# Embedding lookups, pairwise dot products and a three-layer top network

A Trainium2 kernel in raw Bass, and a series of changes to it. Each change is traced through the code, then its result is given.

The kernel handles 512 samples as four tiles of 128. Lookups in the hot tables, and those in table 25 for the last two tiles, are one-hot matmuls against three bfloat16 parts of each table, and the other lookups are gathered or copied row by row into `rows` and turned by tensor-engine transposes. The list `fills` numbers the fills of the PSUM banks used for lookups and turns: the tensor engine counts fills in `turned`, and scalar and vector count emptied banks in `turn_read`. For each tile, small matmuls on `XT` form the pair products, scalar and vector move them into `PAIRS`, and vector adds the few pairs it computes itself. Three dense layers follow, with semaphores ordering every hand-over between engines and DMA queues.

## The inputs

The reference program's inputs, by name, type and shape:

~~~text
r_dense_x: float32 [512, 128]
ids: int32 [512, 26]
tbl_0: float32 [125000, 128]
tbl_1: float32 [1000, 128]
tbl_2: float32 [1250, 128]
tbl_3: float32 [1250, 128]
tbl_4: float32 [1250, 128]
tbl_5: float32 [1000, 128]
tbl_6: float32 [1250, 128]
tbl_7: float32 [1000, 128]
tbl_8: float32 [1250, 128]
tbl_9: float32 [1000, 128]
tbl_10: float32 [12500, 128]
tbl_11: float32 [12500, 128]
tbl_12: float32 [1000, 128]
tbl_13: float32 [12500, 128]
tbl_14: float32 [1250, 128]
tbl_15: float32 [1250, 128]
tbl_16: float32 [12500, 128]
tbl_17: float32 [12500, 128]
tbl_18: float32 [1000, 128]
tbl_19: float32 [1250, 128]
tbl_20: float32 [12500, 128]
tbl_21: float32 [1250, 128]
tbl_22: float32 [12500, 128]
tbl_23: float32 [12500, 128]
tbl_24: float32 [1000, 128]
tbl_25: float32 [1000, 128]
W_top1: float32 [479, 512]
b_top1: float32 [512]
W_top2: float32 [512, 256]
b_top2: float32 [256]
W_top3: float32 [256, 1]
~~~

## The kernel

This version passes the check below.

~~~python
from contextlib import ExitStack
import concourse.bass as bass
from concourse import mybir
F32 = mybir.dt.float32
F16 = mybir.dt.float16
BF16 = mybir.dt.bfloat16
U32 = mybir.dt.uint32
I32 = mybir.dt.int32
I16 = mybir.dt.int16
ALU = mybir.AluOpType
ACT = mybir.ActivationFunctionType
P = 128
BATCH = 512
D = 128
TILES = BATCH // P
NTAB = 26
NVEC = NTAB + 1
SLOTS = 32
FIRST = 7
FEW = [(a, g) for g in range(FIRST) for a in range(g)]
QUAD = 4
NCOL = NVEC - FIRST
PART_COLS = NCOL // 4
BATCH_AT = [0, 48, 96, P]
BATCHES = len(BATCH_AT) - 1
SPARE = SLOTS - NVEC
FEW_PER_CHUNK = 4 * SPARE
FEW_CHUNKS = -(-len(FEW) // FEW_PER_CHUNK)
FEW_COLS = (FEW_CHUNKS - 1) * P + SLOTS
FEW_PARTS = 3
FEW_GO = len(FEW) // FEW_PARTS
ALONE = 3
assert len(FEW) == FEW_PARTS * FEW_GO and FEW_CHUNKS == 2 and len(FEW) - FEW_PER_CHUNK <= SPARE
GRAM_ROWS = SLOTS * (QUAD - 1) + NVEC
H1, H2 = 512, 256
HC1 = H1 // P
BANK = 512
WARM_UP = 8
RING = 3
HOT = [1, 5, 7, 9, 12, 18, 24]
HOT_ROWS = 1000
HOT_PARTS = 125
CHUNKS = HOT_ROWS // HOT_PARTS
PADDED_ROWS = P * CHUNKS
COLD = [f for f in range(NTAB) if f not in HOT]
GROUP_SIZES = [3, 4, 4, 4, 2, 1, 1]
LATE_HOT = 25
ROW_GROUP = 5
IDS_A_LOAD = 32
ROWS_FIRST = 64
LATE_TILE = 2
SLOT_FIELD = [NTAB] + COLD + HOT
LOOKUPS = HOT + [LATE_HOT]
assert COLD[-1] == LATE_HOT
TURNED = 1 + len(COLD)
GROUPS = [list(range(1 + sum(GROUP_SIZES[:g]), 1 + sum(GROUP_SIZES[:g + 1]))) for g in range(len(GROUP_SIZES))]
assert GROUPS[-1] == [TURNED - 1] and GROUPS[ROW_GROUP] == [TURNED - 2]
NG = len(GROUPS)
def groups_of(t):
    return NG if t < LATE_TILE else NG - 1
FEW_AFTER = 2
TURNS_AFTER = [[[1], [2, 3], [4, 5], [6]], [[1, 2], [3, 4], [5], []], [[1, 2], [3], [5], [4]]]
ORDER = [None, range(NG), range(NG - 1), [0] + [g for after in TURNS_AFTER[2] for g in after]]
EARLY_TURNS = [[], [0], [1], [2, 3], [4, 5, 6], []]
def build(nc, x, x_t, ids, row_ids, hot_ids_in, hot_tables, tables, w1_pairs, w1_dense, b1, w2, b2, w3, out):
    n_hot = len(HOT)
    n_look = len(LOOKUPS)
    assert all(t.shape[0] == PADDED_ROWS for t in hot_tables)
    with ExitStack() as ctx:
        def sb(name, shape, dt):
            return ctx.enter_context(nc.sbuf_tensor(name, shape, dt))
        def psum(name, shape, dt=F32):
            return ctx.enter_context(nc.psum_tensor(name, shape, dt))
        def sem(name):
            return ctx.enter_context(nc.semaphore(name))
        idx = sb("idx", [P, TILES, NTAB], U32)
        rows = sb("rows", [P, TILES, TURNED, D], F32)
        ident = sb("ident", [P, P], F32)
        XT = sb("XT", [P, BATCH, SLOTS], F32)
        denseT = sb("denseT", [P, BATCH], F32)
        few = sb("few", [P, TILES, FEW_COLS], F32)
        few_prod = sb("few_prod", [P, 2, D], F32)
        PAIRS = sb("PAIRS", [P, PART_COLS, BATCH], F32)
        W1P = sb("W1P", [P, PART_COLS, H1], F32)
        W1D = sb("W1D", [P, H1], F32)
        W2 = sb("W2", [P, HC1, H2], F32)
        W3 = sb("W3", [P, H2], F32)
        B1 = sb("B1", [P, HC1], F32)
        B2 = sb("B2", [P, H2], F32)
        h1 = sb("h1", [P, HC1, P], F32)
        h2 = sb("h2", [P, H2], F32)
        h2_prod = sb("h2_prod", [P, H2], F32)
        y = sb("y", [P, TILES], F32)
        hot_tab = [sb(f"hot_tab{i}", [P, CHUNKS * D], F32) for i in range(RING)]
        hot_rest = [sb(f"hot_rest{i}", [P, CHUNKS * D], F32) for i in range(2)]
        hot_low = [sb(f"hot_low{i}", [P, CHUNKS * D], BF16) for i in range(2)]
        hot_ids = sb("hot_ids", [P, n_look, BATCH], I16)
        onehot = [sb(f"onehot{i}", [P, CHUNKS, BATCH], BF16) for i in range(2)]
        first_row_i = sb("first_row_i", [P, 1], I32)
        first_row = sb("first_row", [P, 1], F32)
        turn_ps = [psum(f"turn_ps{i}", [P, BANK]) for i in range(2)]
        gram_ps = psum("gram_ps", [P, 4, BANK])
        h1_ps = psum("h1_ps", [P, HC1, P])
        h2_ps = psum("h2_ps", [P, BANK])
        idx_in = sem("idx_in")
        dense_in = sem("dense_in")
        dense_t_in = sem("dense_t_in")
        dense_placed = sem("dense_placed")
        w1_in = sem("w1_in")
        w2_in = sem("w2_in")
        bias_in = sem("bias_in")
        w3_in = sem("w3_in")
        hot_in = [sem(f"hot_in{i}") for i in range(RING)]
        ids_first_in = sem("ids_first_in")
        ids_next_in = sem("ids_next_in")
        ids_rest_in = sem("ids_rest_in")
        rows_fetched = sem("rows_fetched")
        gathered = [sem(f"gathered{g}") for g in range(NG)]
        ident_zero = sem("ident_zero")
        ident_ready = sem("ident_ready")
        iota_ready = sem("iota_ready")
        first_row_ready = sem("first_row_ready")
        padding_clear = sem("padding_clear")
        few_cleared = sem("few_cleared")
        rest_ready = sem("rest_ready")
        low_ready = sem("low_ready")
        onehot_ready = sem("onehot_ready")
        turned = sem("turned")
        turn_read = {"act": sem("turn_read_act"), "dve": sem("turn_read_dve")}
        gram_ready = sem("gram_ready")
        few_step = sem("few_step")
        pairs_zero = sem("pairs_zero")
        pairs_act = sem("pairs_act")
        pairs_dve = sem("pairs_dve")
        h1_sum = sem("h1_sum")
        h1_ready = sem("h1_ready")
        h2_sum = sem("h2_sum")
        h2_biased = sem("h2_biased")
        h1_ready_dve = sem("h1_ready_dve")
        y_ready = sem("y_ready")
        stored = sem("stored")
        block = ctx.enter_context(nc.Block())
        last_hot = ("hot", n_hot - 1, 1, TILES)
        late_hot = ("hot", n_hot, LATE_TILE, TILES)
        fills = []
        for n in range(n_hot - 1):
            fills += [("hot", n, 0, TILES)] + [("turn", 0, g) for g in EARLY_TURNS[n]]
        fills.append(("hot", n_hot - 1, 0, 1))
        n_first = len(fills)
        fills.append(("turn", 1, 0))
        for t in range(TILES):
            fills.append(("few", t))
            if t == 0:
                fills.append(last_hot)
            if t < TILES - 1:
                fills += [("turn", t + 1, g) for g in ORDER[t + 1] if t or g]
            if t == LATE_TILE - 1:
                fills.append(late_hot)
        fill_no = {item: i for i, item in enumerate(fills)}
        reader = ["act" if i < n_first or item in (last_hot, late_hot) or (item[0] == "turn" and item[2] % 2 == 0) else "dve"
                  for i, item in enumerate(fills)]
        few_bank = {t: turn_ps[fill_no[("few", t)] % 2] for t in range(TILES)}
        other_bank = turn_ps[1 - fill_no[("few", TILES - 1)] % 2]
        def fill_bank(i):
            early = [turn_ps[0][:], turn_ps[1][:], gram_ps[:, 0, :], gram_ps[:, 1, :]]
            return early[i % 4] if i < n_first else turn_ps[i % 2][:]
        def bank_before(i):
            if i < n_first:
                return i - 4
            return max([j for j in range(n_first) if j % 4 == i % 2], default=-1) if i - 2 < n_first else i - 2
        def wait_emptied(eng, upto):
            for who in ("act", "dve"):
                count = reader[:upto + 1].count(who)
                if count:
                    eng.wait_ge(turn_read[who], count)
        def fills_for_tile(t):
            return max(i for i, item in enumerate(fills)
                       if (item[2] <= t < item[3] if item[0] == "hot" else item[0] == "turn" and item[1] == t))
        def hot_done(n):
            return max(i for i, item in enumerate(fills) if item[:2] == ("hot", n)) + 1
        def gather_count(g):
            return len(GROUPS[g])
        def load_hot(eng, n):
            if n >= RING:
                eng.wait_ge(turned, hot_done(n - RING))
            eng.dma_start(hot_tab[n % RING][:], hot_tables[n].rearrange("(p c) d -> p (c d)", c=CHUNKS)) \
                .then_inc(hot_in[n % RING], 16)
        @block.sync
        def _(sp):
            def fetch_rows(lo, hi):
                s = GROUPS[ROW_GROUP][0]
                table = tables[SLOT_FIELD[s]]
                for a in range(lo, hi, IDS_A_LOAD):
                    _, picked = nc.values_load_multi_w_load_instructions(
                        row_ids[0:1, a:a + IDS_A_LOAD], engines=[mybir.EngineType.SP], min_val=0,
                        max_val=table.shape[0] - 1,
                        skip_runtime_bounds_check_because="the lookup's ids are rows of their table by definition")
                    for k, row in enumerate(picked):
                        sp.dma_start(rows[a + k:a + k + 1, TILES - 1, s, :], table[bass.ds(row, 1), :]) \
                            .then_inc(rows_fetched, 16)
            load_hot(sp, 0)
            sp.dma_start(hot_ids[:, 1:3, :], hot_ids_in[:, 1:3, :]).then_inc(ids_next_in, 16)
            load_hot(sp, 1)
            sp.dma_start(rows[:, :, 0, :], x.rearrange("(p t) d -> p t d", t=TILES)).then_inc(dense_in, 16)
            sp.dma_start(hot_ids[:, 3:n_look, :], hot_ids_in[:, 3:n_look, :]).then_inc(ids_rest_in, 16)
            sp.dma_start(denseT[:], x_t).then_inc(dense_t_in, 16)
            load_hot(sp, 2)
            fetch_rows(0, ROWS_FIRST)
            sp.dma_start(W1P[:], w1_pairs).then_inc(w1_in, 16)
            sp.dma_start(W1D[:], w1_dense).then_inc(w1_in, 16)
            sp.dma_start(B1[:], b1).then_inc(bias_in, 16)
            sp.dma_start(B2[:], b2).then_inc(w3_in, 16)
            sp.dma_start(W2[:], w2.rearrange("(c p) n -> p c n", p=P)).then_inc(w2_in, 16)
            sp.dma_start(W3[:], w3).then_inc(w3_in, 16)
            fetch_rows(ROWS_FIRST, P)
            sp.wait_ge(y_ready, TILES)
            sp.dma_start(out.rearrange("(p t) o -> p (t o)", t=TILES), y[:]).then_inc(stored, 16)
            sp.wait_ge(stored, 16)
        @block.gpsimd
        def _(pool):
            pool.wait_ge(ident_zero, 1)
            pool.affine_select(out=ident[:], in_=ident[:], compare_op=ALU.not_equal, fill=1.0, base=0,
                               pattern=[[-1, P]], channel_multiplier=1).then_inc(ident_ready, 1)
            pool.iota(first_row_i[:], pattern=[[1, 1]], base=0, channel_multiplier=-CHUNKS).then_inc(iota_ready, 1)
            nc.gpsimd.memset(few[:], 0.0).then_inc(few_cleared, 1)
            pool.wait_ge(idx_in, 16)
            for t in range(TILES):
                for g in range(groups_of(t)):
                    if t == TILES - 1 and g == ROW_GROUP:
                        continue
                    if t:
                        pool.wait_ge(gathered[g], 16 * gather_count(g) * t)
                    for s in GROUPS[g]:
                        f = SLOT_FIELD[s]
                        pool.indirect_dma_start(
                            rows[:, t, s, :], None, tables[f],
                            bass.IndirectOffsetOnAxis(ap=idx[:, t, f:f + 1], axis=0)) \
                            .then_inc(gathered[g], 16)
        def empty_bank(eng, copy, i):
            eng.wait_ge(turned, i + 1)
            ps = fill_bank(i)
            item = fills[i]
            if item[0] == "hot":
                _, n, a, b = item
                slot = TURNED + n if n < n_hot else TURNED - 1
                copy(XT[:, a * P:b * P, slot], ps[:, 0:(b - a) * P]).then_inc(turn_read[reader[i]], 1)
                return
            _, t, g = item
            s0, n = GROUPS[g][0], len(GROUPS[g])
            here = slice(t * P, (t + 1) * P)
            copy(XT[:, here, s0:s0 + n],
                 ps[:, 0:n * P].rearrange("d (f s) -> d s f", f=n)).then_inc(turn_read[reader[i]], 1)
        def h1_out(t, n):
            if t == TILES - 1:
                return [h1_ps[:, 0, :], gram_ps[:, 2, 0:P], other_bank[:, 0:P], few_bank[t][:, 0:P]][n]
            return h1_ps[:, n, :]
        def move_pairs(eng, copy, t, i, quads, done):
            eng.wait_ge(gram_ready, BATCHES * t + i + 1)
            fours = (BATCH_AT[i + 1] - BATCH_AT[i]) // (2 * QUAD)
            banks = gram_ps[:, 2 * (i % 2):2 * (i % 2) + 2, 0:fours * QUAD * NCOL]
            b0, b1 = t * P + BATCH_AT[i], t * P + BATCH_AT[i + 1]
            for j in quads:
                for s in range(4):
                    cols = slice(j * NCOL + s * PART_COLS, j * NCOL + (s + 1) * PART_COLS)
                    src = banks[32 * j:32 * j + NVEC].rearrange("a k (q n) -> a k q n", q=fours)[:, :, :, cols]
                    dst = PAIRS[32 * s:32 * s + NVEC, :, b0:b1] \
                        .rearrange("a n (k q j) -> a k q j n", q=fours, j=QUAD)[:, :, :, j, :]
                    last = copy(dst, src)
            last.then_inc(done, 1)
        @block.scalar
        def _(act):
            def copy(dst, src):
                return nc.scalar.copy(dst, src)
            def relu1(t, n):
                nc.scalar.activation(h1[:, n, :], h1_out(t, n), ACT.Relu,
                                     bias=B1[:, n:n + 1]).then_inc(h1_ready, 1)
            def zero_pairs(a, b):
                zeros = few[:, 0:1, 0:P].broadcast_to([P, b - a, P])
                for c in range(TILES):
                    cols = slice(c * P, (c + 1) * P)
                    last = nc.scalar.activation(PAIRS[:, a:b, cols], zeros, ACT.Identity)
                last.then_inc(pairs_zero, 1)
            act.dma_start(idx[:], ids).then_inc(idx_in, 16)
            act.dma_start(hot_ids[:, 0, :], hot_ids_in[:, 0, :]).then_inc(ids_first_in, 16)
            act.wait_ge(few_cleared, 1)
            zero_pairs(0, PART_COLS // 2)
            zero_pairs(PART_COLS // 2, PART_COLS)
            nc.scalar.activation(XT[:, :, NVEC:SLOTS], few[:, 0:1, 0:SPARE].broadcast_to([P, BATCH, SPARE]),
                                 ACT.Identity).then_inc(padding_clear, 1)
            act.wait_ge(dense_t_in, 16)
            copy(XT[:, :, 0], denseT[:]).then_inc(dense_placed, 1)
            for i in range(n_first):
                empty_bank(act, copy, i)
                if fills[i][0] == "hot" and RING <= fills[i][1] + RING < n_look:
                    load_hot(act, fills[i][1] + RING)
            def first_layer(t):
                if t == 0:
                    act.wait_ge(bias_in, 16)
                act.wait_ge(h1_sum, t + 1)
                for n in range(HC1):
                    relu1(t, n)
            empty_bank(act, copy, fill_no[("turn", 1, 0)])
            for t in range(TILES):
                for i in range(BATCHES):
                    move_pairs(act, copy, t, i, (0, 1), pairs_act)
                if t == 0:
                    empty_bank(act, copy, fill_no[last_hot])
                if t == TILES - 1:
                    break
                for g in range(0 if t else 2, groups_of(t + 1), 2):
                    empty_bank(act, copy, fill_no[("turn", t + 1, g)])
                if t == LATE_TILE - 1:
                    empty_bank(act, copy, fill_no[late_hot])
                first_layer(t)
            for n in (0, 2):
                act.wait_ge(h1_sum, t + n + 1)
                relu1(t, n)
        @block.vector
        def _(dve):
            def copy(dst, src):
                return nc.vector.tensor_copy(dst, src)
            def few_pairs(t, part):
                if part == 0:
                    dve.wait_ge(few_cleared, 1)
                    if t == 0:
                        dve.wait_ge(pairs_zero, 2)
                    dve.wait_ge(dense_in, 16)
                for g in range(NG):
                    if GROUPS[g][0] < FIRST:
                        dve.wait_ge(gathered[g], 16 * gather_count(g) * (t + 1))
                for i in range(part * FEW_GO, (part + 1) * FEW_GO):
                    a, g = FEW[i]
                    step = len(FEW) * t + i
                    if step and step % ALONE == 0:
                        dve.wait_ge(few_step, step)
                    elif step >= 2:
                        dve.wait_ge(few_step, step - 1)
                    col = few_place(i)[1] * P + few_place(i)[0]
                    nc.vector.tensor_tensor_reduce(
                        out=few_prod[:, step % 2, :], in0=rows[:, t, a, :], in1=rows[:, t, g, :], scale=1.0,
                        scalar=0.0, op0=ALU.mult, op1=ALU.add,
                        accum_out=few[:, t, col:col + 1]).then_inc(few_step, 1)
            def add_few(t):
                here = slice(t * P, (t + 1) * P)
                dve.wait_ge(pairs_act, BATCHES * (t + 1))
                dve.wait_ge(pairs_dve, BATCHES * (t + 1))
                dve.wait_ge(turned, fill_no[("few", t)] + 1)
                nc.vector.tensor_tensor(PAIRS[:, 0, here], PAIRS[:, 0, here], few_bank[t][:, 0:P], ALU.add)
                nc.vector.tensor_tensor(PAIRS[0:SLOTS, 1, here], PAIRS[0:SLOTS, 1, here],
                                        few_bank[t][0:SLOTS, P:2 * P], ALU.add).then_inc(turn_read["dve"], 1)
            def relu_dve(t, n):
                dve.wait_ge(h1_sum, t + n + 1)
                nc.vector.tensor_scalar(h1[:, n, :], h1_out(t, n), B1[:, n:n + 1], 0.0,
                                        ALU.add, ALU.max).then_inc(h1_ready_dve, 1)
            def finish(t):
                dve.wait_ge(h2_sum, t + 1)
                if t:
                    dve.wait_ge(y_ready, t)
                else:
                    dve.wait_ge(w3_in, 32)
                nc.vector.tensor_tensor(h2[:], h2_ps[:, 0:H2], B2[:], ALU.add).then_inc(h2_biased, 1)
                dve.wait_ge(h2_biased, t + 1)
                nc.vector.scalar_tensor_tensor(h2_prod[:], h2[:], 0.0, W3[:], ALU.max, ALU.mult,
                                               accum_out=y[:, t:t + 1]).then_inc(y_ready, 1)
            nc.vector.memset(ident[:], 0.0).then_inc(ident_zero, 1)
            dve.wait_ge(iota_ready, 1)
            copy(first_row[:], first_row_i[:]).then_inc(first_row_ready, 1)
            def prepare_table(n, samples):
                b = n % 2
                part = slice(0, HOT_PARTS)
                tab = hot_tab[n % RING][part, :]
                if n >= 2:
                    dve.wait_ge(turned, hot_done(n - 2))
                dve.wait_ge([ids_first_in, ids_next_in, ids_next_in, ids_rest_in][min(n, 3)], 16)
                for k in range(CHUNKS):
                    nc.vector.tensor_scalar(onehot[b][part, k, samples], hot_ids[part, n, samples],
                                            first_row[part, 0:1], float(k),
                                            ALU.add, ALU.is_equal).then_inc(onehot_ready, 1)
                dve.wait_ge(hot_in[n % RING], 16 * (n // RING + 1))
                high = tab.bitcast(BF16)[:, 1::2]
                nc.vector.tensor_tensor(hot_rest[b][part, :], tab, high, ALU.subtract).then_inc(rest_ready, 1)
                dve.wait_ge(rest_ready, n + 1)
                mid = hot_rest[b][part, :].bitcast(BF16)[:, 1::2]
                nc.vector.tensor_tensor(hot_low[b][part, :], hot_rest[b][part, :], mid,
                                        ALU.subtract).then_inc(low_ready, 1)
            dve.wait_ge(first_row_ready, 1)
            for n in range(n_hot):
                prepare_table(n, slice(0, BATCH))
            for part in range(FEW_PARTS):
                few_pairs(0, part)
            for t in range(TILES):
                for i in range(BATCHES):
                    move_pairs(dve, copy, t, i, (2, 3), pairs_dve)
                add_few(t)
                if t:
                    finish(t - 1)
                if t == TILES - 1:
                    break
                for part in range(FEW_PARTS):
                    few_pairs(t + 1, part)
                    empty_bank(dve, copy, fill_no[("turn", t + 1, 2 * part + 1)])
                if t == LATE_TILE - 2:
                    prepare_table(n_hot, slice(LATE_TILE * P, BATCH))
            dve.wait_ge(bias_in, 16)
            relu_dve(t, 1)
            relu_dve(t, 3)
            finish(t)
        @block.tensor
        def _(pe):
            pe.wait_ge(ident_ready, 1)
            for _ in range(WARM_UP):
                nc.tensor.matmul(h2_ps[:, 0:P], ident[:], ident[:], start=True, stop=True)
            def bank_free(i):
                if bank_before(i) >= 0:
                    wait_emptied(pe, bank_before(i))
            def fill(item):
                i = fill_no[item]
                ps = fill_bank(i)
                bank_free(i)
                if item[0] == "hot":
                    _, n, lo, hi = item
                    b = n % 2
                    ps = ps[:, 0:(hi - lo) * P]
                    part = slice(0, HOT_PARTS)
                    words = [hot_tab[n % RING][part, :].bitcast(BF16), hot_rest[b][part, :].bitcast(BF16)]
                    pe.wait_ge(hot_in[n % RING], 16 * (n // RING + 1))
                    for which in range(3):
                        if which == 1:
                            pe.wait_ge(rest_ready, n + 1)
                        if which == 2:
                            pe.wait_ge(low_ready, n + 1)
                        for k in range(CHUNKS):
                            if which == 0:
                                pe.wait_ge(onehot_ready, CHUNKS * n + k + 1)
                            if which < 2:
                                w = words[which][:, 2 * k * D + 1:2 * (k + 1) * D:2]
                            else:
                                w = hot_low[b][part, k * D:(k + 1) * D]
                            last = nc.tensor.matmul(ps, w, onehot[b][part, k, lo * P:hi * P],
                                                    start=(which == 0 and k == 0), stop=(which == 2 and k == CHUNKS - 1))
                    last.then_inc(turned, 1)
                    return
                _, t, g = item
                if t == TILES - 1 and g == ROW_GROUP:
                    pe.wait_ge(rows_fetched, 16 * P)
                else:
                    pe.wait_ge(gathered[g], 16 * gather_count(g) * (t + 1))
                for k, s in enumerate(GROUPS[g]):
                    last = nc.tensor.transpose(ps[:, k * P:(k + 1) * P], rows[:, t, s, :], ident[:])
                last.then_inc(turned, 1)
            def turn_few(t):
                i = fill_no[("few", t)]
                bank_free(i)
                pe.wait_ge(few_step, len(FEW) * (t + 1))
                nc.tensor.transpose(few_bank[t][:, 0:P], few[:, t, 0:P], ident[:])
                nc.tensor.transpose(few_bank[t][0:SLOTS, P:2 * P], few[:, t, P:FEW_COLS], ident[:]).then_inc(turned, 1)
            def gram(t, i):
                if i == 0:
                    wait_emptied(pe, max(n_first - 1, fills_for_tile(t)))
                b = BATCHES * t + i
                if b >= 2:
                    pe.wait_ge(pairs_act, b - 1)
                    pe.wait_ge(pairs_dve, b - 1)
                fours = (BATCH_AT[i + 1] - BATCH_AT[i]) // (2 * QUAD)
                for q in range(2 * fours):
                    s0 = t * P + BATCH_AT[i] + q * QUAD
                    four = XT[:, s0:s0 + QUAD, :]
                    o = (q % fours) * QUAD * NCOL
                    last = nc.tensor.matmul(gram_ps[0:GRAM_ROWS, 2 * (i % 2) + q // fours, o:o + QUAD * NCOL],
                                            four.rearrange("d s f -> d (s f)")[:, 0:GRAM_ROWS], four[:, :, FIRST:NVEC],
                                            start=True, stop=True)
                last.then_inc(gram_ready, 1)
            def layer1_dense(t, n):
                nc.tensor.matmul(h1_out(t, n), W1D[:, n * P:(n + 1) * P], denseT[:, t * P:(t + 1) * P],
                                 start=True, stop=False)
            def layer1_pairs(t, n):
                order = list(range(FEW_CHUNKS, PART_COLS)) + list(range(FEW_CHUNKS))
                for k in order:
                    if n == 0 and k == order[0]:
                        pe.wait_ge(pairs_act, BATCHES * (t + 1))
                        pe.wait_ge(pairs_dve, BATCHES * (t + 1))
                    if n == 0 and k == 0:
                        wait_emptied(pe, fill_no[("few", t)])
                    last = nc.tensor.matmul(h1_out(t, n), W1P[:, k, n * P:(n + 1) * P], PAIRS[:, k, t * P:(t + 1) * P],
                                            start=False, stop=(k == order[-1]))
                if t == TILES - 1 or n == HC1 - 1:
                    last.then_inc(h1_sum, 1)
            def layer2(t):
                if t:
                    pe.wait_ge(y_ready, t)
                for k in range(HC1):
                    if t == TILES - 1 and k % 2:
                        pe.wait_ge(h1_ready_dve, k // 2 + 1)
                    else:
                        pe.wait_ge(h1_ready, HC1 * t + (k // 2 if t == TILES - 1 else k) + 1)
                    last = nc.tensor.matmul(h2_ps[:, 0:H2], h1[:, k, :], W2[:, k, :], start=(k == 0), stop=(k == HC1 - 1))
                last.then_inc(h2_sum, 1)
            for item in fills[:n_first]:
                fill(item)
            fill(("turn", 1, 0))
            pe.wait_ge(padding_clear, 1)
            pe.wait_ge(dense_placed, 1)
            for t in range(TILES):
                if t:
                    turn_few(t)
                for i in range(BATCHES):
                    gram(t, i)
                    if t == 0 and i == FEW_AFTER:
                        turn_few(t)
                if t == 0:
                    fill(last_hot)
                    pe.wait_ge(w1_in, 32)
                else:
                    if t == 1:
                        pe.wait_ge(w2_in, 16)
                    layer2(t - 1)
                if t == TILES - 1:
                    break
                if t:
                    fill(("turn", t + 1, 0))
                    pe.wait_ge(h1_ready, HC1 * t)
                for n in range(HC1):
                    layer1_dense(t, n)
                    layer1_pairs(t, n)
                    for g in TURNS_AFTER[t][n]:
                        fill(("turn", t + 1, g))
                    if t == LATE_TILE - 1 and n == HC1 - 2:
                        fill(late_hot)
            pe.wait_ge(pairs_act, BATCHES * (t + 1) - 1)
            pe.wait_ge(pairs_dve, BATCHES * (t + 1) - 1)
            for n in range(HC1 - 1):
                layer1_dense(t, n)
            for n in range(HC1):
                if n == HC1 - 1:
                    layer1_dense(t, n)
                layer1_pairs(t, n)
            layer2(t)
def few_place(i):
    chunk, i = divmod(i, FEW_PER_CHUNK)
    quadrant, row = divmod(i, SPARE)
    return SLOTS * quadrant + NVEC + row, chunk
def pair_rows():
    rows = []
    slot = {f: s for s, f in enumerate(SLOT_FIELD)}
    n = 0
    for i in range(NVEC):
        for j in range(i + 1, NVEC):
            a, g = sorted((slot[i], slot[j]))
            if g < FIRST:
                rows.append((*few_place(FEW.index((a, g))), n))
            else:
                s, k = divmod(g - FIRST, PART_COLS)
                rows.append((32 * s + a, k, n))
            n += 1
    return rows, n
def kernel(**inputs):
    import numpy as _np
    import concourse.bacc as _bacc
    from concourse import mybir as _mybir
    from concourse.bass_utils import run_bass_kernel_spmd as _run
    nc = _bacc.Bacc("TRN2", target_bir_lowering=False, num_devices=1)
    arrays, args = {}, {}
    def give(name, a):
        a = _np.ascontiguousarray(a)
        arrays[f"in_{name}_dram"] = a
        args[name] = nc.dram_tensor(f"in_{name}_dram", a.shape, _mybir.dt.from_np(a.dtype), kind="ExternalInput").ap()
        return args[name]
    x = give("r_dense_x", inputs["r_dense_x"])
    x_t = give("x_t", _np.asarray(inputs["r_dense_x"]).reshape(P, TILES, D).transpose(2, 1, 0).reshape(D, BATCH))
    by_tile = _np.asarray(inputs["ids"]).reshape(P, TILES, NTAB)
    ids = give("ids", by_tile.view(_np.uint32))
    hot_ids = _np.ascontiguousarray(by_tile.transpose(2, 1, 0)[LOOKUPS]).view(_np.int16)[..., ::2].reshape(len(LOOKUPS), BATCH)
    row_ids = give("row_ids", by_tile[:, TILES - 1, SLOT_FIELD[GROUPS[ROW_GROUP][0]]].reshape(1, P))
    hot_ids = give("hot_ids", _np.broadcast_to(hot_ids, (P, *hot_ids.shape)))
    tables = [give(f"tbl_{f}", inputs[f"tbl_{f}"]) for f in range(NTAB)]
    fill_up = _np.zeros((PADDED_ROWS - HOT_ROWS, D), _np.float32)
    hot_tables = [give(f"hot_{f}", _np.concatenate([_np.asarray(inputs[f"tbl_{f}"]), fill_up])) for f in LOOKUPS]
    w1 = _np.asarray(inputs["W_top1"])
    where, n_pairs = pair_rows()
    p, k, r = (_np.array(c) for c in zip(*where))
    w1_pairs = _np.zeros((P, PART_COLS, H1), w1.dtype)
    w1_pairs[p, k] = w1[r]
    w1p = give("w1_pairs", w1_pairs)
    w1d = give("w1_dense", w1[n_pairs:])
    b1 = give("b_top1", _np.asarray(inputs["b_top1"]).reshape(HC1, P).T)
    w2 = give("W_top2", inputs["W_top2"])
    b2 = give("b_top2", _np.broadcast_to(_np.asarray(inputs["b_top2"]), (P, H2)))
    w3 = give("W_top3", _np.broadcast_to(_np.asarray(inputs["W_top3"]).reshape(H2), (P, H2)))
    out = nc.dram_tensor("out_0_dram", (BATCH, 1), _mybir.dt.float32, kind="ExternalOutput").ap()
    build(nc, x, x_t, ids, row_ids, hot_ids, hot_tables, tables, w1p, w1d, b1, w2, b2, w3, out)
    r = _run(nc, [arrays], core_ids=[0])
    return r.results[0]["out_0_dram"]
~~~

## The check

Each version is built for the chip and then run in the instruction-level simulator with its race detector on. The run must end, and the outputs must be finite and agree with the reference within bounds. A version can fail by a data race (a PSUM bank conflict among them), a semaphore race, a deadlock, NaN or inf, wrong values, a read of memory that it has not written, or a refusal by the build. The simulator fills memory that was never written with NaN and refuses most reads of bytes that still belong to an earlier tile.

## Change 1, to the kernel above

~~~diff
--- before.py
+++ after.py
@@ -226,8 +226,6 @@
             pool.wait_ge(idx_in, 16)
             for t in range(TILES):
                 for g in range(groups_of(t)):
-                    if t == TILES - 1 and g == ROW_GROUP:
-                        continue
                     if t:
                         pool.wait_ge(gathered[g], 16 * gather_count(g) * t)
                     for s in GROUPS[g]:
~~~

The change removes the skip in the gpsimd loop, so the indirect gather for `ROW_GROUP` in the last tile is issued as well. Two things are to be checked: whether all writes to that slot of `rows` in tile `TILES - 1` are ordered against one another, and whether the wait on `rows_fetched` before the transpose covers every DMA that writes the slot.

`fetch_rows` writes slot 18 of tile 3 with 128 one-row copies on the sync queue, and neither call waits for gpsimd. With the skip gone, gpsimd also gathers into `rows[:, t, s, :]` for t = 3 and s = 18, on all 128 partitions. In front of that gather stand `idx_in` at 16 and `gathered[5]` at 16 × 1 × 3 = 48, and neither says anything about `rows_fetched`. Each partition has two writers on different queues, and the Trainium skill's page "DMA: Bandwidth & Descriptors" leaves only a waited completion semaphore to order two copies. The writes to `rows` race.

The transpose waits for `rows_fetched` at 2048, the 128 row copies. The gather takes `gathered[5]` to 64, which no line awaits, so the transpose's read is unordered against it too. The transpose stands behind all 128 copies, so the colliding writers are met first.

Both writers bring the same table rows, because `row_ids` is cut from the ids in `idx`. A chip would end with the same values, but the check rejects the unordered pair.

Verdict: it fails with a data race.

Result: the version failed with a data race.

~~~text
RaceCondition: Single-core race (core 0)
WRITE(rows) without proper synchronization with prior op WRITE(rows) that updates rows_fetched to 16, but this WRITE only waited on rows_fetched >= 0. Both are SDMA packets (numbered per (queue, engine) ring, over the whole run, in the order their producers registered them): prior is packets on HWDGE queue of SP (qSPDynamicHW) engines 0 (#7 on engine 0); current is packets on SWDGE queue 0 (qPoolDynamic) engines 0,1,2,3,4,5,6,7,8,9,10,11,12,13,14,15 (#73 on engine 0): different DMA queues, and nothing but a waited semaphore orders packets across queues. Remedy: wait the earlier DMA's semaphore [cut]
[cut]
~~~

## Change 2, to the kernel above

~~~diff
--- before.py
+++ after.py
@@ -45,24 +45,21 @@
 COLD = [f for f in range(NTAB) if f not in HOT]
 GROUP_SIZES = [3, 4, 4, 4, 2, 1, 1]
 LATE_HOT = 25
-ROW_GROUP = 5
-IDS_A_LOAD = 32
-ROWS_FIRST = 64
 LATE_TILE = 2
 SLOT_FIELD = [NTAB] + COLD + HOT
 LOOKUPS = HOT + [LATE_HOT]
 assert COLD[-1] == LATE_HOT
 TURNED = 1 + len(COLD)
 GROUPS = [list(range(1 + sum(GROUP_SIZES[:g]), 1 + sum(GROUP_SIZES[:g + 1]))) for g in range(len(GROUP_SIZES))]
-assert GROUPS[-1] == [TURNED - 1] and GROUPS[ROW_GROUP] == [TURNED - 2]
+assert GROUPS[-1] == [TURNED - 1]
 NG = len(GROUPS)
 def groups_of(t):
     return NG if t < LATE_TILE else NG - 1
 FEW_AFTER = 2
-TURNS_AFTER = [[[1], [2, 3], [4, 5], [6]], [[1, 2], [3, 4], [5], []], [[1, 2], [3], [5], [4]]]
+TURNS_AFTER = [[[1], [2, 3], [4, 5], [6]], [[1, 2], [3, 4], [5], []], [[1, 2], [3], [4], [5]]]
 ORDER = [None, range(NG), range(NG - 1), [0] + [g for after in TURNS_AFTER[2] for g in after]]
 EARLY_TURNS = [[], [0], [1], [2, 3], [4, 5, 6], []]
-def build(nc, x, x_t, ids, row_ids, hot_ids_in, hot_tables, tables, w1_pairs, w1_dense, b1, w2, b2, w3, out):
+def build(nc, x, x_t, ids, hot_ids_in, hot_tables, tables, w1_pairs, w1_dense, b1, w2, b2, w3, out):
     n_hot = len(HOT)
     n_look = len(LOOKUPS)
     assert all(t.shape[0] == PADDED_ROWS for t in hot_tables)
@@ -114,7 +111,6 @@
         ids_first_in = sem("ids_first_in")
         ids_next_in = sem("ids_next_in")
         ids_rest_in = sem("ids_rest_in")
-        rows_fetched = sem("rows_fetched")
         gathered = [sem(f"gathered{g}") for g in range(NG)]
         ident_zero = sem("ident_zero")
         ident_ready = sem("ident_ready")
@@ -187,17 +183,6 @@
                 .then_inc(hot_in[n % RING], 16)
         @block.sync
         def _(sp):
-            def fetch_rows(lo, hi):
-                s = GROUPS[ROW_GROUP][0]
-                table = tables[SLOT_FIELD[s]]
-                for a in range(lo, hi, IDS_A_LOAD):
-                    _, picked = nc.values_load_multi_w_load_instructions(
-                        row_ids[0:1, a:a + IDS_A_LOAD], engines=[mybir.EngineType.SP], min_val=0,
-                        max_val=table.shape[0] - 1,
-                        skip_runtime_bounds_check_because="the lookup's ids are rows of their table by definition")
-                    for k, row in enumerate(picked):
-                        sp.dma_start(rows[a + k:a + k + 1, TILES - 1, s, :], table[bass.ds(row, 1), :]) \
-                            .then_inc(rows_fetched, 16)
             load_hot(sp, 0)
             sp.dma_start(hot_ids[:, 1:3, :], hot_ids_in[:, 1:3, :]).then_inc(ids_next_in, 16)
             load_hot(sp, 1)
@@ -205,14 +190,13 @@
             sp.dma_start(hot_ids[:, 3:n_look, :], hot_ids_in[:, 3:n_look, :]).then_inc(ids_rest_in, 16)
             sp.dma_start(denseT[:], x_t).then_inc(dense_t_in, 16)
             load_hot(sp, 2)
-            fetch_rows(0, ROWS_FIRST)
+            sp.wait_ge(turned, hot_done(4))
             sp.dma_start(W1P[:], w1_pairs).then_inc(w1_in, 16)
             sp.dma_start(W1D[:], w1_dense).then_inc(w1_in, 16)
             sp.dma_start(B1[:], b1).then_inc(bias_in, 16)
             sp.dma_start(B2[:], b2).then_inc(w3_in, 16)
             sp.dma_start(W2[:], w2.rearrange("(c p) n -> p c n", p=P)).then_inc(w2_in, 16)
             sp.dma_start(W3[:], w3).then_inc(w3_in, 16)
-            fetch_rows(ROWS_FIRST, P)
             sp.wait_ge(y_ready, TILES)
             sp.dma_start(out.rearrange("(p t) o -> p (t o)", t=TILES), y[:]).then_inc(stored, 16)
             sp.wait_ge(stored, 16)
@@ -226,8 +210,6 @@
             pool.wait_ge(idx_in, 16)
             for t in range(TILES):
                 for g in range(groups_of(t)):
-                    if t == TILES - 1 and g == ROW_GROUP:
-                        continue
                     if t:
                         pool.wait_ge(gathered[g], 16 * gather_count(g) * t)
                     for s in GROUPS[g]:
@@ -441,10 +423,7 @@
                     last.then_inc(turned, 1)
                     return
                 _, t, g = item
-                if t == TILES - 1 and g == ROW_GROUP:
-                    pe.wait_ge(rows_fetched, 16 * P)
-                else:
-                    pe.wait_ge(gathered[g], 16 * gather_count(g) * (t + 1))
+                pe.wait_ge(gathered[g], 16 * gather_count(g) * (t + 1))
                 for k, s in enumerate(GROUPS[g]):
                     last = nc.tensor.transpose(ps[:, k * P:(k + 1) * P], rows[:, t, s, :], ident[:])
                 last.then_inc(turned, 1)
@@ -570,7 +549,6 @@
     by_tile = _np.asarray(inputs["ids"]).reshape(P, TILES, NTAB)
     ids = give("ids", by_tile.view(_np.uint32))
     hot_ids = _np.ascontiguousarray(by_tile.transpose(2, 1, 0)[LOOKUPS]).view(_np.int16)[..., ::2].reshape(len(LOOKUPS), BATCH)
-    row_ids = give("row_ids", by_tile[:, TILES - 1, SLOT_FIELD[GROUPS[ROW_GROUP][0]]].reshape(1, P))
     hot_ids = give("hot_ids", _np.broadcast_to(hot_ids, (P, *hot_ids.shape)))
     tables = [give(f"tbl_{f}", inputs[f"tbl_{f}"]) for f in range(NTAB)]
     fill_up = _np.zeros((PADDED_ROWS - HOT_ROWS, D), _np.float32)
@@ -587,6 +565,6 @@
     b2 = give("b_top2", _np.broadcast_to(_np.asarray(inputs["b_top2"]), (P, H2)))
     w3 = give("W_top3", _np.broadcast_to(_np.asarray(inputs["W_top3"]).reshape(H2), (P, H2)))
     out = nc.dram_tensor("out_0_dram", (BATCH, 1), _mybir.dt.float32, kind="ExternalOutput").ap()
-    build(nc, x, x_t, ids, row_ids, hot_ids, hot_tables, tables, w1p, w1d, b1, w2, b2, w3, out)
+    build(nc, x, x_t, ids, hot_ids, hot_tables, tables, w1p, w1d, b1, w2, b2, w3, out)
     r = _run(nc, [arrays], core_ids=[0])
     return r.results[0]["out_0_dram"]
~~~

The change drops the row-by-row fetch so gpsimd gathers every group of `groups_of(t)`, swaps two entries in `TURNS_AFTER[2]`, and puts a wait on `turned` before the weight loads. Two things are to be checked: whether `turned` can reach `hot_done(4)` without anything sync loads after that wait, and whether `fills` matches the order in which the tensor engine fills and scalar and vector empty the banks.

`("hot", 4, 0, TILES)` is entry 8 of `fills`, so the new wait asks for `turned` at 9. Entries 0 to 8 are tables 0 to 4 and groups 0 to 3 of tile 0. Tables 0, 1 and 2, `x`, `denseT` and the later hot ids are issued by sync ahead of the wait. Scalar loads `idx`, the first hot ids, and tables 3 and 4, the last two behind `turned` at 1 and 2. The weights are first awaited at `pe.wait_ge(w1_in, 32)`, after the early fills, so the wait passes.

`ORDER[3]` becomes 0 to 5, at entries 32 to 37. The tensor engine fills group 0, then 1 and 2, 3, 4, 5 after the four layer-one columns. Scalar empties 0, 2, 4 and vector 1, 3, 5, in rising order. Entries 36 and 37 wait for 34 and 35 to be emptied.

Gpsimd now gathers group 5 in all four tiles, so `gathered[5]` reaches 64, exactly what its last transpose awaits. That gather is the slot's only writer.

Verdict: it passes the check.

Result: the version passed the check.

## Change 3, on top of change 2

~~~diff
--- before.py
+++ after.py
@@ -143,13 +143,12 @@
             fills += [("hot", n, 0, TILES)] + [("turn", 0, g) for g in EARLY_TURNS[n]]
         fills.append(("hot", n_hot - 1, 0, 1))
         n_first = len(fills)
-        fills.append(("turn", 1, 0))
         for t in range(TILES):
             fills.append(("few", t))
             if t == 0:
                 fills.append(last_hot)
             if t < TILES - 1:
-                fills += [("turn", t + 1, g) for g in ORDER[t + 1] if t or g]
+                fills += [("turn", t + 1, g) for g in range(groups_of(t + 1))]
             if t == LATE_TILE - 1:
                 fills.append(late_hot)
         fill_no = {item: i for i, item in enumerate(fills)}
@@ -183,6 +182,7 @@
                 .then_inc(hot_in[n % RING], 16)
         @block.sync
         def _(sp):
+            sp.dma_start(idx[:], ids).then_inc(idx_in, 16)
             load_hot(sp, 0)
             sp.dma_start(hot_ids[:, 1:3, :], hot_ids_in[:, 1:3, :]).then_inc(ids_next_in, 16)
             load_hot(sp, 1)
~~~

The change moves `("turn", 1, 0)` in `fills` to after `last_hot` and adds a load of `idx` on the sync queue. Two things are to be checked: whether `fill_no[("turn", 1, 0)]` agrees with where the tensor and scalar engines handle that fill, and whether `idx_in` at 16 means that no write to `idx` is outstanding.

`n_first` is 14, and the list continues with `("few", 0)` at 14, `last_hot` at 15 and `("turn", 1, 0)` at 16. The tensor engine still calls `fill(("turn", 1, 0))` straight after the 14 early fills. `bank_before(16)` is 14, so it waits for one count of `turn_read["dve"]`. Vector gives that count in `add_few(0)`, behind `gram_ready`, and the grams come later in the tensor program. Scalar waits for `turned` at 17 with 14 reached. That circle is a deadlock.

A race is met sooner. Scalar's first instruction is `act.dma_start(idx[:], ids)`, and sync now opens with the same copy. Neither waits, and they run on two queues, so two writes to all of `idx` are unordered before any fill begins.

Both add 16 to `idx_in`, a total of 32, while gpsimd waits for 16. The Trainium skill's page "DMA: Bandwidth & Descriptors" describes how early engine completions of one copy fill the other's count. The same eight engines from each copy reach 16 with partitions of `idx` still missing.

Verdict: it fails with a data race.

Result: the version failed with a data race.

~~~text
RaceCondition: Single-core race (core 0)
WRITE(idx) without proper synchronization with prior op WRITE(idx) that updates idx_in to 16, but this WRITE only waited on idx_in >= 0. Both are SDMA packets (numbered per (queue, engine) ring, over the whole run, in the order their producers registered them): prior is packets on HWDGE queue of SP (qSPDynamicHW) engines 0,1,2,3,4,5,6,7,8,9,10,11,12,13,14,15 (#0 on engine 0); current is packets on HWDGE queue of Activation (qActDynamicHW) engines 0,1,2,3,4,5,6,7,8,9,10,11,12,13,14,15 (#0 on engine 0): different DMA queues, and nothing but a waited semaphore orders packets across queues. Remedy [cut]
[cut]
~~~

## Change 4, to the kernel above

This one passes the check and is taken as given; later changes start from it.

~~~diff
--- before.py
+++ after.py
@@ -54,7 +54,7 @@
 assert COLD[-1] == LATE_HOT
 TURNED = 1 + len(COLD)
 GROUPS = [list(range(1 + sum(GROUP_SIZES[:g]), 1 + sum(GROUP_SIZES[:g + 1]))) for g in range(len(GROUP_SIZES))]
-assert GROUPS[-1] == [TURNED - 1] and GROUPS[ROW_GROUP] == [TURNED - 2]
+assert GROUPS[-1] == [TURNED - 1]
 NG = len(GROUPS)
 def groups_of(t):
     return NG if t < LATE_TILE else NG - 1
~~~

## Change 5, on top of change 4

~~~diff
--- before.py
+++ after.py
@@ -441,10 +441,7 @@
                     last.then_inc(turned, 1)
                     return
                 _, t, g = item
-                if t == TILES - 1 and g == ROW_GROUP:
-                    pe.wait_ge(rows_fetched, 16 * P)
-                else:
-                    pe.wait_ge(gathered[g], 16 * gather_count(g) * (t + 1))
+                pe.wait_ge(gathered[g], 16 * gather_count(g) * (t + 1))
                 for k, s in enumerate(GROUPS[g]):
                     last = nc.tensor.transpose(ps[:, k * P:(k + 1) * P], rows[:, t, s, :], ident[:])
                 last.then_inc(turned, 1)
~~~

The change makes the tensor engine wait on `gathered[g]` before every turn, including the `ROW_GROUP` turn of the last tile that waited on `rows_fetched`. Two things are to be checked: whether `gathered[ROW_GROUP]` is incremented often enough to reach `16 * gather_count(g) * TILES`, and whether the transpose is ordered after every DMA that writes its slot of `rows`.

Gpsimd's loop still holds `if t == TILES - 1 and g == ROW_GROUP:` with `continue`, so slot 18 is gathered for tiles 0, 1 and 2 only. Each gather adds 16, and `gathered[5]` ends at 48. Ahead of `("turn", 3, 5)` the tensor engine now waits for 16 × 1 × 4 = 64. No other line increments that semaphore, so the wait never passes.

The last tile's slot 18 is written by the 128 row copies of `fetch_rows`, which take `rows_fetched` to 2048. No line waits on that semaphore any more, so the transpose is no longer ordered after all of its writers. This second fault is not reached, because the first wait keeps the transpose from issuing.

That turn is entry 36 of `fills`, so `turned` stays at 36. Vector stops in `empty_bank` for it, needing 37, and scalar stops on group 4, entry 37, needing 38. `finish(2)` is behind vector's stop, so `y_ready` stays at 2 while sync waits for 4. No engine can move, and the kernel deadlocks.

Verdict: it deadlocks.

Result: the version deadlocked.

~~~text
DeadlockException: Deadlock detected!
simulate(): machine quiescent with 55 timeline(s) still parked — deadlock:
  core 0 I-1397: parked on SemWait { wait: SyncWait { sync_type: semaphore, id: 131, ant_name: Some("turned"), wait_mode: sem_ge_imm, wait_value: Some(38), wait_reg: None }, receive_overhead_ns: 8 }
  core 0 I-1399: parked on DeviceAcquire { device: Engine { engine: Activation, component: WAIT_STAGE }, role: OTHER, parts: DeviceParts { mask: 65535, mode: 0 } }
  core 0 I-1400: parked on DeviceAcquire { device: Engine { engine: Activation, component: WAIT_STAGE }, role: OTHER, parts: DeviceParts { mask: 65535, mode: 0 } }
  core 0 I-1401: parked on DeviceAcquire { device: Engine { engine: Activation, component: WAIT_STAGE }, role: OTHER, parts: DeviceParts { mask: 65535, mode: 0 } }
[cut]
~~~
